# A change to a kernel

A Trainium2 kernel in raw Bass. Each change is traced through the code before it is run; then its result is given, and at the end why.

## The inputs

The reference program's inputs, by name, type and shape:

~~~text
x: float32 [2048, 256]
adj: float32 [2048, 2048]
L0_gnn_Wq: float32 [256, 2048]
L0_gnn_Wk: float32 [256, 2048]
L0_gnn_Wv: float32 [256, 2048]
L0_gnn_Wout: float32 [2048, 256]
L1_gnn_W1: float32 [256, 64]
L1_gnn_W2: float32 [64, 64]
L1_gnn_W3: float32 [256, 64]
L1_gnn_U1: float32 [2, 256, 256]
L1_gnn_U2: float32 [2, 256, 256]
L1_gnn_U3: float32 [2, 256, 256]
L1_gnn_gamma: float32 [256]
L1_gnn_beta: float32 [256]
L2_gnn_W: float32 [256, 256]
L2_gnn_b: float32 [256]
L3_gnn_weight: float32 [256, 256]
~~~

## The kernel

This version passes the check below. Parts that the changes do not touch are left out, as marked.

~~~python
from contextlib import ExitStack
import concourse.bass as bass
from concourse import mybir
F32 = mybir.dt.float32
F16 = mybir.dt.float16
BF16 = mybir.dt.bfloat16
I32 = mybir.dt.int32
U32 = mybir.dt.uint32
ALU = mybir.AluOpType
ACT = mybir.ActivationFunctionType
X = mybir.AxisListType.X
ABSMAX = bass.bass_isa.ReduceOp.absmax
ds = bass.ds
P = 128
N, D, HEADS = 2048, 256, 8
T = N // P
KC = D // P
CH = N // (N // HEADS)
ROWS = N // HEADS
BANK = 512
# ... lines 21 to 27 left out
A_SCALE = 64.0
X_SCALE = 1024.0
# ... lines 30 to 33 left out
L2_ROOM = 128.0
# ... lines 35 to 37 left out
class Chain:
    def __init__(self, engine, sem, base=0):
        self.engine, self.sem, self.base, self.n = engine, sem, base, 0
    def __call__(self, ins):
        self.note(ins)
        self.wait()
    def wait(self):
        self.engine.wait_ge(self.sem, self.base + self.n)
    def note(self, ins):
        self.n += 1
        ins.then_inc(self.sem, 1)
# ... lines 49 to 61 left out
def build(nc, a, out):
    g = ExitStack()
    def sb(stack, name, shape, dt=F32):
        return stack.enter_context(nc.sbuf_tensor(name, shape, dt))
    def ps(stack, name, shape, dt=F32):
        return stack.enter_context(nc.psum_tensor(name, shape, dt))
    with g:
        def phase(run, *args, **kwargs):
            own = []
            def sem(name):
                own.append(nc.alloc_semaphore(name))
                return own[-1]
            run(nc, sb, ps, sem, *args, **kwargs)
            nc.clear_and_free_semaphores(own)
            nc.all_engine_barrier()
        bias_d = nc.dram_tensor("bias_scratch", (T, P, N), F32, kind="Internal").ap()
        at_d = nc.dram_tensor("adjT_scratch", (T, P, 2 * N), F16, kind="Internal").ap()
        x_d = nc.dram_tensor("x_scratch", (P, T, D), F32, kind="Internal").ap()
        acc = sb(g, "acc", [P, T, D])
        ident = sb(g, "ident", [P, P])
        am = sb(g, "am", [P, 4])
        winv = sb(g, "winv", [P, 4])
        sc = sb(g, "sc", [P, 8])
# ... lines 85 to 90 stand in the diff
            hT_hi = sb(c, "hT_hi", [P, KC, N], F16)
# ... lines 92 to 110 stand in the diff
                QT, KT = sb(c1, "logit_q", [P, N]), sb(c1, "logit_k", [P, N])
# ... lines 112 to 118 stand in the diff
                phase(refresh, "u3", XA, XA, ident, halfp, weight=a["L1_gnn_U3"][1], onto=Y)
            AT = sb(c, "adjT", [P, T, 2, T, P], F16)
            W3, bb = sb(c, "l3_w", [P, KC, D]), sb(c, "l2_bias", [P, D])
            l2_out, l3_in, l3_out = sb(c, "l2_out", [P, 2, T]), sb(c, "l3_in", [P, T]), sb(c, "l3_out", [P, T])
            Hq = [sb(c, f"h_{n}", [P, T, D], F16) for n in ("hi", "lo")]
            phase(onward, a, Y, acc, x_d, at_d, AT, at_here, ident, halfp, gb, scales, wtop, W3, bb, l2_out, l3_in, l3_out, Hq)
            phase(last, AT, at_here, ident, ident16, halfp, W3, bb, acc, Y, Hq, l2_out, l3_in, l3_out, out)
        nc.clear_and_free_semaphores(at_here)
def setup(nc, sb, ps, sem, a, bias_d, acc, ident, am, winv, sc, halfp, WH, WL, hT_hi, hT_lo):
    w_loaded = [sem(f"{w}_loaded") for w in ("wq", "wk", "wv", "wout")]
    x_loaded, rest_loaded = sem("x_loaded"), sem("rest_loaded")
    dve, pool = sem("setup_dve"), sem("setup_pool")
    extremes, largest, powers, w_hi, stats_done = sem("extremes"), sem("largest"), sem("powers"), sem("w_hi"), sem("stats_done")
    rstd_done, centred, rectified, h_tp, h_hi, h_lo = (sem(s) for s in ("rstd_done", "centred", "rectified", "h_tp", "h_hi", "h_lo"))
    ident_made = sem("ident_made")
# ... lines 134 to 141 left out
        block = nc.Block()
        with block:
            @block.sync
            def _(sp):
                sp.dma_start(hx[:, :, :], a["x"].rearrange("(t p) d -> p t d", p=P)).then_inc(x_loaded, 16)
                for n, w in enumerate(("Wq", "Wk", "Wv")):
                    sp.dma_start(stage[n][:, :, :], a["L0_gnn_" + w].rearrange("(k p) n -> p k n", p=P)).then_inc(w_loaded[n], 16)
                sp.dma_start(wo[:, :, :], a["L0_gnn_Wout"].rearrange("(t p) d -> p t d", p=P)).then_inc(w_loaded[3], 16)
                sp.wait_ge(extremes, 1)
                for q in range(2):
                    sp.dma_start(acc[:, :, :].rearrange("p (c q) d -> p c q d", q=2)[:, :, q, :],
                                 nodes(a["x"])[:, :, q, :]).then_inc(rest_loaded, 16)
                sp.wait_ge(rest_loaded, 32)
# ... lines 155 to 204 left out
            def _(s):
                for t in range(T):
                    s.wait_ge(centred, t + 1)
                    nc.scalar.activation(hx[:, t, :], hx[:, t, :], ACT.Relu, scale=H_SCALE).then_inc(rectified, 1)
                s.wait_ge(powers, 1)
                for n in range(3):
                    nc.scalar.activation(WH[n][:, :, :], stage[n][:, :, :], ACT.Copy, scale=winv[:, n:n + 1]).then_inc(w_hi, 1)
                for b in range(2 * T // 4):
                    k, t0 = b % KC, b // KC * BANK
                    s.wait_ge(h_tp, b + 1)
                    nc.scalar.activation(hT_hi[:, k, t0:t0 + BANK], tp[b % 2][:, :], ACT.Copy).then_inc(h_hi, 1)
            @block.tensor
            def _(pe):
                pe.wait_ge(ident_made, 1)
                pe.wait_ge(rectified, T)
                for b in range(2 * T // 4):
                    k, t0 = b % KC, b // KC * 4
                    if b >= 2:
                        pe.wait_ge(h_lo, b - 1)
                    for t in range(4):
                        last = nc.tensor.transpose(tp[b % 2][:, t * P:(t + 1) * P], hx[:, t0 + t, k * P:(k + 1) * P], ident[:, :])
                    last.then_inc(h_tp, 1)
def adjacency(nc, sb, ps, sem, adj, bias_d, at_d, sc, ident, deg, row_mask):
    loaded = [sem(f"adj_loaded{u}") for u in range(4)]
    (copied, zeroed, made, dve, tposed, hi_done, lo_done, summed) = (
        sem("adj_" + s) for s in ("copied", "zeroed", "made", "dve", "tposed", "hi", "lo", "summed"))
    stored = [sem(f"bias_stored{q}") for q in range(2)]
    at_stored = [sem(f"at_stored{q}") for q in range(2)]
    rows = adj.rearrange("(q p c) m -> c q p m", q=2, p=P, c=CH)
    AHEAD = 4
    HALF = N // 2
    with ExitStack() as c:
        A = [sb(c, f"adj_rows{u}", [P, N]) for u in range(AHEAD)]
        W = [sb(c, f"adj_permuted{q}", [P, N]) for q in range(2)]
        E = sb(c, "adj_zero", [P, N])
# ... lines 240 to 245 left out
        block = nc.Block()
        with block:
            @block.sync
            def _(sp):
                def store(i, u):
                    n, q, turn = AHEAD * i + u, u % 2, 2 * i + u // 2
                    sp.wait_ge(made, n + 1 + FREE)
                    sp.dma_start(bias_d[ds(n, 1), :, :].rearrange("a p m -> p (a m)"), B[q][:, :]).then_inc(stored[q], 16)
                    sp.wait_ge(lo_done, 2 * n + 2 + 2 * FREE)
                    sp.dma_start(at_d[ds(n, 1), :, :].rearrange("a p m -> p (a m)"),
                                 AT[q][:, :, :, :].rearrange("p x m n -> p (x m n)")).then_inc(at_stored[q], 16)
                for u in range(AHEAD):
                    sp.dma_start(A[u][:, :], rows[u // 2, u % 2, :, :]).then_inc(loaded[u], 16)
                with sp.Fori(0, T // AHEAD) as i:
                    for u in range(AHEAD):
                        store(i, u)
                for q in range(2):
                    sp.wait_ge(stored[q], 16 * CH + 16)
                    sp.wait_ge(at_stored[q], 16 * CH + 16)
            @block.tensor
            def _(pe):
                with pe.Fori(0, T // AHEAD) as i:
                    for u in range(AHEAD):
                        n, q = AHEAD * i + u, u % 2
                        pe.wait_ge(loaded[u], 16 * i + 16)
                        rows_u = permuted(A[u][:, :])
                        for h in range(2):
                            pe.wait_ge(lo_done, 2 * n + h + 1)
                            for t in range(T // 2 * h, T // 2 * (h + 1)):
                                last = nc.tensor.transpose(TP[q][:, t * P:(t + 1) * P], rows_u[:, t // 2, t % 2 * P:(t % 2 + 1) * P], ident[:, :])
                            last.then_inc(tposed, 1)
# ... lines 277 to 299 left out
            def _(v):
# ... lines 301 to 309 left out
                with v.Fori(0, T // AHEAD) as i:
                    for u in range(AHEAD):
# ... lines 312 to 314 left out
                        nc.vector.tensor_scalar(E[:, :], W[q][:, :], 0.0, FAR, ALU.is_equal, ALU.mult).then_inc(zeroed, 1)
                        v.wait_ge(zeroed, n + 1)
                        v.wait_ge(stored[q], 16 * turn + 16)
                        nc.vector.scalar_tensor_tensor(out=B[q][:, :], in0=W[q][:, :], scalar=sc[:, 2:3], in1=E[:, :],
                                                       op0=ALU.mult, op1=ALU.add, accum_out=count[:, ds(n, 1)]).then_inc(made, 1)
# ... lines 320 to 326 left out
                link = Chain(v, dve)
                v.wait_ge(lo_done, 2 * T + 2 * FREE)
                nc.vector.tensor_reduce(deg[:, 1, :], col[:, :, :], X, ALU.add).then_inc(summed, 1)
                v.wait_ge(made, T + FREE)
                link(nc.vector.tensor_scalar(count[:, :], count[:, :], 1.0 / FAR, None, ALU.mult))
                link(nc.vector.scalar_tensor_tensor(out=row_mask[:, 1, 0:T], in0=count[:, :], scalar=0.5, in1=count[:, :],
                                                    op0=ALU.is_ge, op1=ALU.mult))
# ... lines 334 to 344 stand in the diff
    wo_rows = wout.rearrange("(h k p) d -> h p k d", k=KC, p=P)
    with ExitStack() as c:
        VT = [sb(c, f"vT_{n}", [P, KC, N], F16) for n in ("hi", "lo")]
        QT = [sb(c, f"qT_{n}", [P, KC, N], F16) for n in ("hi", "lo")]
        KT = [sb(c, f"kT_{n}", [P, KC, N], F16) for n in ("hi", "lo")]
        VW = [sb(c, f"vw_{n}", [P, T, D], F16) for n in ("hi", "lo")]
        WO = [sb(c, f"wo_{n}", [P, KC, D], F16) for n in ("hi", "lo")]
        wo_st = sb(c, "wo_stage", [P, KC, D])
        B = [sb(c, f"bias{n}", [P, N]) for n in range(2)]
        E = [sb(c, f"e{n}", [P, N]) for n in range(2)]
        EH, EL = (sb(c, f"e_{n}", [P, N], F16) for n in ("hi", "lo"))
# ... lines 356 to 361 stand in the diff
        bank = [L[b // 2][:, b % 2 * BANK:(b % 2 + 1) * BANK] for b in range(4)]
        kinds = [(1, KT), (0, QT), (2, VT), None]
        def m0(par): return small[:, par, 0:1]
        def m1(par): return small[:, par, 1:2]
        def nb(par): return small[:, par, 2:3]
        def ssum(par): return small[:, par, 3:4]
        def masked(par): return small[:, par, 4:5]
        def r(par): return small[:, par, 5:6]
        block = nc.Block()
        with block:
            @block.sync
            def _(sp):
                def bias(t, par):
                    sp.dma_start(B[par][:, :], bias_d[ds(t, 1), :, :].rearrange("a p m -> p (a m)")).then_inc(bias_par[par], 16)
                def turned(i, par):
                    sp.wait_ge(hi_s, i + 1)
                    sp.wait_ge(av_done, i - 1 + PT_FREE)
                    sp.sem_inc(ready, 1)
                    sp.dma_start_transpose(PT[par][0][:, :, :], EH[:, :]).then_inc(hi_turned, 16)
                    sp.wait_ge(lo_s, i + 1 + LO_FREE)
                    sp.sem_inc(ready, 1)
                    sp.dma_start_transpose(PT[par][1][:, :, :], EL[:, :]).then_inc(lo_turned, 16)
                def item(i, after, par):
                    sp.wait_ge(logits_read, 2 * i + 2 + READS_FREE)
                    bias(after, par)
                    turned(i, par)
                def items(h):
                    with sp.Fori(0, T // 2 - 1) as j:
                        for par in range(2):
# ... lines 391 to 406 stand in the diff
            def _(pe):
                def project(h, n):
                    kind = kinds[n]
# ... lines 410 to 437 left out
                def qk(i, t, first=None):
# ... lines 439 to 450 left out
                def av(i, par, h):
                    pe.wait_ge(vw_free, PER_VW * (h + 1) + VW_FREE)
                    pe.wait_ge(av_free, i + 1)
# ... lines 454 to 460 left out
                def items(h):
                    with pe.Fori(0, T // 2 - 1) as j:
                        for par in range(2):
                            t = 2 * j + par
                            qk(T * h + t + 2, t + 2)
# ... lines 466 to 471 stand in the diff
                with pe.Fori(0, HEADS - 1) as h:
                    items(h)
                    for n in range(3):
                        project(h + 1, n)
                    av(T * h + T - 2, 0, h)
                    qk(T * h + T, 0, h + 1)
                    av(T * h + T - 1, 1, h)
                    project(h + 1, 3)
                    qk(T * h + T + 1, 1)
                items(HEADS - 1)
                av(T * HEADS - 2, 0, HEADS - 1)
                av(T * HEADS - 1, 1, HEADS - 1)
            def batch(n, u, b):
                source = VP[b % 2][:, :] if kinds[n] is None else bank[b]
# ... lines 486 to 491 stand in the diff
                    s.wait_ge(maxed, i + 1)
                    nc.scalar.activation(masked(par), nb(par), ACT.Exp, bias=minus[:, 0:1], scale=1.0)
                    nc.scalar.activation(E[par][:, :], E[par][:, :], ACT.Exp, bias=nb(par), scale=sc[:, 0:1],
# ... lines 495 to 498 left out
                    nc.scalar.activation(EH[:, :], E[par][:, :], ACT.Copy, scale=P_SCALE).then_inc(hi_s, 1)
# ... lines 500 to 505 left out
                def begin(h):
                    s.wait_ge(wo_loaded, 16 * (h + 1))
                    nc.scalar.activation(WO[0][:, :, :], wo_st[:, :, :], ACT.Copy, scale=winv[:, 3:4]).then_inc(wo_hi_s, 1)
# ... lines 509 to 513 left out
                def items(h):
                    with s.Fori(0, T // 2 - 1) as j:
                        for par in range(2):
                            exp(T * h + 2 * j + par + 2, par)
# ... lines 518 to 523 left out
            def _(v):
                nc.vector.memset(minus[:, :], MASKED).then_inc(bank_free, BANKS_FREE)
                nc.vector.memset(small[:, :, :], 0.0).then_inc(wo_lo_s, 1)
                v.wait_ge(wo_lo_s, 1)
                v.wait_ge(bank_free, BANKS_FREE)
                nc.vector.memset(small[:, :, :], 0.0).then_inc(logits_read, READS_FREE)
                v.wait_ge(logits_read, READS_FREE)
                nc.vector.memset(small[:, :, :], 0.0).then_inc(vw_free, VW_FREE)
                v.wait_ge(vw_free, VW_FREE)
                nc.vector.memset(small[:, :, :], 0.0).then_inc(av_free, AV_FREE)
                v.wait_ge(av_free, AV_FREE)
                nc.vector.memset(small[:, :, :], 0.0).then_inc(av_done, PT_FREE)
# ... lines 536 to 541 stand in the diff
                def masks(t, par, link):
                    link.note(nc.vector.tensor_copy(small[:, par, 6:8], row_mask[:, :, ds(t, 1)].rearrange("p x a -> p (x a)")))
                def peak(i, t, par, half, link):
# ... lines 545 to 547 left out
                    link.note(nc.vector.tensor_copy(spare[:, half:half + 1], minus[:, :]))
# ... lines 549 to 552 left out
                def peaks(i, t, par, link):
# ... lines 554 to 557 left out
                    nc.vector.tensor_scalar(nb(par), m1(par), sc[:, 1:2], None, ALU.mult).then_inc(maxed, 1)
# ... lines 559 to 568 left out
                def add(i, t, par, link):
                    link.wait()
                    v.wait_ge(av_done, i + 1 + PT_FREE)
                    nc.vector.scalar_tensor_tensor(out=acc[:, ds(t, 1), :].rearrange("p a d -> p (a d)"), in0=AV[par][:, :], scalar=r(par),
                                                   in1=acc[:, ds(t, 1), :].rearrange("p a d -> p (a d)"),
                                                   op0=ALU.mult, op1=ALU.add).then_inc(av_free, 1)
# ... lines 575 to 579 left out
                            nc.vector.scalar_tensor_tensor(out=to[1], in0=source, scalar=VW_SCALE if n == 3 else 1.0, in1=to[0],
                                                           op0=ALU.mult, op1=ALU.subtract).then_inc(vw_free if n == 3 else bank_free, 1)
                def weights(h):
# ... lines 583 to 590 stand in the diff
                            i, t = T * h + 2 * j + par, 2 * j + par
                            lo(i + 1, 1 - par, link)
# ... lines 593 to 611 stand in the diff
                    evacuate(h + 1, 0)
                    lo(T * h + T - 1, 1, link)
# ... lines 614 to 618 left out
                    add(T * h + T - 1, T - 1, 1, link)
                    evacuate(h + 1, 3)
# ... lines 621 to 707 stand in the diff
    asked, powed, aimed, made, tp_s, xt_s, prod_s, cut_s, lo_s, dve = (
        sem("onw_" + s) for s in ("asked", "powed", "aimed", "made", "turned", "xT", "product", "cut", "lo", "dve"))
# ... lines 710 to 712 left out
    with ExitStack() as c:
        w2, wT = sb(c, "l2_w", [P, KC, D]), sb(c, "l2_wT", [P, KC, D])
        row, ones = sb(c, "l2_b_row", [1, D]), sb(c, "l2_ones", [1, P])
# ... lines 716 to 722 left out
        w_tp, bc = ps(c, "l2_tp", [P, BANK]), ps(c, "l2_bc", [P, D])
# ... lines 724 to 726 left out
        block = nc.Block()
        with block:
            @block.sync
            def _(sp):
                sp.dma_start(w2[:, :, :], a["L2_gnn_W"].rearrange("(k p) n -> p k n", p=P)).then_inc(w_loaded, 16)
                sp.dma_start(W3[:, :, :], a["L3_gnn_weight"].rearrange("(k p) n -> p k n", p=P)).then_inc(w_loaded, 16)
                sp.dma_start(row[:, :], a["L2_gnn_b"].rearrange("(a d) -> a d", a=1)).then_inc(w_loaded, 16)
                for b in range(QUADS):
                    sp.dma_start(add[:, QUAD * b:QUAD * (b + 1), :], shifted_d[:, QUAD * b:QUAD * (b + 1), :]).then_inc(x_here[b], 16)
                sp.wait_ge(w_loaded, 48)
                for b in range(QUADS):
                    sp.wait_ge(x_here[b], 16)
                for t in range(T):
                    sp.dma_start(AT[:, t, :, :, :].rearrange("p x m n -> p (x m n)"), at_d[t, :, :]).then_inc(at_here[t], 16)
            @block.gpsimd
            def _(pl):
                def power(n):
                    x, b = ASKS[n]
                    q = slice(QUAD * b, QUAD * (b + 1))
                    pl.wait_ge(asked, n + 1)
                    nc.gpsimd.tensor_tensor(rstd[:, x, q], rstd[:, x, q], halfp[:, q], ALU.pow).then_inc(powed, 1)
                for n in range(len(ASKS)):
                    power(n)
# ... lines 750 to 884 left out
def last(nc, sb, ps, sem, AT, at_here, ident, ident16, halfp, W3, bb, acc, spent, Hq, l2_out, l3_in, l3_out, out):
    biased, prod_s, added, asked, powed, aimed, made, tp_s, xt_s, u_s, hi_s, lo_s, sum_s, xs_s, final, stored, dve = (
# ... lines 887 to 891 left out
    with ExitStack() as c:
# ... lines 893 to 904 left out
        block = nc.Block()
        with block:
            @block.sync
            def _(sp):
                for t in range(T):
                    sp.wait_ge(final, t + 1)
                    sp.dma_start(nodes(out)[:, t // 2, t % 2, :], acc[:, t, :]).then_inc(stored, 16)
                sp.wait_ge(stored, 16 * T)
            @block.gpsimd
            def _(pl):
                def bias(tiles):
# ... lines 916 to 1007 left out
            def _(v):
# ... lines 1009 to 1019 left out
                def aim(b):
                    q = slice(QUAD * b, QUAD * (b + 1))
                    link.wait()
                    nc.vector.tensor_scalar(rstd[:, q], mv[:, q, 1], LN_EPS, None, ALU.add).then_inc(asked, 1)
                    v.wait_ge(powed, b + 1)
# ... lines 1025 to 1036 left out
                        remainder(t // QUAD - 1)
                remainder(QUADS - 1)
                for t in range(T):
# ... lines 1040 to 1049 stand in the diff
    with ExitStack() as c:
        if norm:
            stats, mv, rstd = sb(c, name + "_stats", [P, T, 6]), sb(c, name + "_mv", [P, T, 2]), sb(c, name + "_rstd", [P, T])
        if parts:
            rest = sb(c, name + "_rest", [P, T, D])
        if turn:
            xT = [sb(c, f"{name}_xT{n}", [P, KC, BANK]) for n in range(2)]
            TP = [[ps(c, f"{name}_tp{n}{k}", [P, BANK]) for k in range(KC)] for n in range(2)]
        if weight is not None:
            W = sb(c, name + "_w", [P, KC, D])
            U = [ps(c, f"{name}_u{n}", [P, BANK]) for n in range(2)]
        if logits is not None:
            w1, w2, w3, QT, KT = logits
            Q, K = ps(c, name + "_q", [64, BANK]), ps(c, name + "_k", [P, BANK])
# ... lines 1064 to 1069 stand in the diff
                    sp.dma_start(W[:, :, :], weight.rearrange("(k p) d -> p k d", p=P)).then_inc(w_loaded, 16)
            @block.gpsimd
            def _(pl):
                if norm:
                    pl.wait_ge(stats_done, 1)
                    nc.gpsimd.tensor_tensor(rstd[:, :], rstd[:, :], halfp[:, :], ALU.pow).then_inc(rstd_done, 1)
                if bias is not None:
                    for t in range(T):
                        pl.wait_ge(centred, t + 1)
                        nc.gpsimd.tensor_tensor(bias[0][:, t, :], bias[0][:, t, :], bias[1][:, :], ALU.add).then_inc(biased, 1)
            if turn:
                @block.tensor
                def _(pe):
                    def turned(b):
                        if norm:
                            pe.wait_ge(ready, QUAD * b + QUAD)
                        if b >= 2:
                            pe.wait_ge(xt_s, KC * (b - 1))
# ... lines 1088 to 1090 left out
                        last.then_inc(tp_s, 1)
                    def products(b):
                        pe.wait_ge(xt_s, KC * (b + 1))
                        x = xT[b % 2]
                        if weight is not None:
                            if b:
                                pe.wait_ge(u_read, QUAD * b)
# ... lines 1098 to 1101 left out
                        if logits is not None:
                            if b:
                                pe.wait_ge(q_read, 2 * b)
                            for o, w in ((Q, w1[:, :, :]), (K, w3x)):
                                for k in range(KC):
                                    last = nc.tensor.matmul(o[:, :], w[:, k, :], x[:, k, :], start=(k == 0), stop=(k == 1))
# ... lines 1108 to 1113 stand in the diff
                            products(b - 1)
                    products(QUADS - 1)
                    if logits is not None:
                        pe.wait_ge(q_read, 2 * QUADS)
                        for b in range(QUADS):
                            nc.tensor.matmul(TP[b // 2][b % 2][:, :], w2x, QT[0:64, b * BANK:(b + 1) * BANK],
                                             start=True, stop=True).then_inc(w2_s, 1)
            @block.scalar
            def _(s):
                for b in range(QUADS + 2):
                    if norm and b < QUADS:
                        for t in range(QUAD * b, QUAD * b + QUAD):
                            s.wait_ge(centred, t + 1)
                            nc.scalar.activation(dst[:, t, :], dst[:, t, :], ACT.Relu).then_inc(ready, 1)
                    if turn and 1 <= b <= QUADS:
                        s.wait_ge(tp_s, b)
                        if b >= 3:
                            s.wait_ge(prod_s, b - 2)
# ... lines 1132 to 1142 left out
            def _(v):
                link = Chain(v, dve)
                def read(b):
# ... lines 1146 to 1153 left out
                    if logits is not None:
                        nc.vector.tensor_copy(QT[0:64, b * BANK:(b + 1) * BANK], Q[:, :]).then_inc(q_read, 1)
                        nc.vector.tensor_copy(in_order(KT[:, :])[:, QUAD // 2 * b:QUAD // 2 * (b + 1), :, :],
                                              K[:, :].rearrange("d (c q p) -> d c q p", q=2, p=P)).then_inc(q_read, 1)
                def cut(b):
                    tiles = range(QUAD * b, QUAD * b + QUAD)
                    v.wait_ge(scaled, QUAD * b + QUAD)
                    for t in tiles:
                        link.note(nc.vector.tensor_copy(parts[0][:, t, :], rest[:, t, :]))
                    link.wait()
# ... lines 1164 to 1166 left out
                    if lo_gain is not None:
                        link.wait()
                        for t in tiles:
                            link.note(nc.vector.tensor_scalar(parts[1][:, t, :], rest[:, t, :], lo_gain, None, ALU.mult))
                if norm:
                    normalize_stats(nc, v, link, src, stats, mv)
                    nc.vector.tensor_scalar(rstd[:, :], mv[:, :, 1], LN_EPS, None, ALU.add).then_inc(stats_done, 1)
                    v.wait_ge(rstd_done, 1)
# ... lines 1175 to 1180 stand in the diff
                    if parts and b:
                        cut(b - 1)
                if parts:
                    cut(QUADS - 1)
                if logits is not None:
                    for b in range(QUADS):
                        v.wait_ge(w2_s, b + 1)
                        nc.vector.tensor_copy(QT[:, b * BANK:(b + 1) * BANK], TP[b // 2][b % 2][:, :]).then_inc(w2_read, 1)
def nucleus(nc, sb, ps, sem, name, QT, KT, parts, out, ident, diffusion):
    weights, at_d, scales, ident16, y, sc, Xp, Xf, Xb, step = diffusion
    jobs = [(Xp, 2)] if step == 0 else [(Xf, 1), (Xb, 1)]
    (u_loaded, hi_loaded, lo_loaded, s_prod, rsc_s, xs_s, parts_s, rest_cut, s_tp, s_xt, weighted, y_s) = (
        sem(f"{name}_{s}") for s in ("u_loaded", "at_hi", "at_lo", "s_product", "row_scales", "xs", "xs_hi", "xs_lo", "xs_turned",
                                     "xs_T", "weighted", "y"))
    (scores, peaked, exped, masked_s, rs_s, tp_s, hi_s, rest_s, lo_s, prod_s, out_s, minus_made) = (
        sem(f"{name}_{s}") for s in ("scores", "peaked", "exped", "masked", "kept_inverse", "turned", "hi", "rest", "lo", "product",
                                     "out", "minus_made"))
    (asked, flagged, pchain) = (sem(f"{name}_{s}") for s in ("asked", "flagged", "pool_chain"))
# ... lines 1199 to 1202 left out
    with ExitStack() as c:
# ... lines 1204 to 1212 left out
        small = sb(c, name + "_small", [P, 12, G])
        top, kept = sb(c, name + "_top", [P, G, 8]), sb(c, name + "_kept", [P, G, 8])
# ... lines 1215 to 1245 left out
        block = nc.Block()
        with block:
            @block.sync
            def _(sp):
                for n, u in enumerate(weights):
                    sp.dma_start(U[:, n, :, :], u.rearrange("(k p) d -> p k d", p=P)).then_inc(u_loaded, 16)
                for t in range(T):
                    if t:
                        sp.wait_ge(s_prod, len(jobs) * t)
                    sp.dma_start(AH[:, :, :].rearrange("p m n -> p (m n)"), at_d[t, :, 0:N]).then_inc(hi_loaded, 16)
                    sp.dma_start(AL[:, :, :].rearrange("p m n -> p (m n)"), at_d[t, :, N:2 * N]).then_inc(lo_loaded, 16)
            @block.tensor
            def _(pe):
# ... lines 1259 to 1290 left out
                def logits(g, k):
# ... lines 1292 to 1498 left out
            def _(pl):
                link = Chain(pl, pchain)
                def spread(n):
                    pl.wait_ge(asked, n)
                    link(nc.gpsimd.partition_all_reduce(got[:, :], ask[:, :], P, ABSMAX))
                    nc.gpsimd.tensor_copy(flag[:, :], got[:, :]).then_inc(flagged, 1)
                for n in range((9, 4)[step]):
                    spread(n + 1)
# ... lines 1507 to 1509 left out
                def link(ins):
                    v.drain()
# ... lines 1512 to 1892 left out
def finish(nc, sb, ps, sem, acc, out):
    stored = sem("out_stored")
    block = nc.Block()
    with block:
        @block.sync
        def _(sp):
            for q in range(2):
                sp.dma_start(nodes(out)[:, :, q, :], acc[:, :, :].rearrange("p (c q) d -> p c q d", q=2)[:, :, q, :]).then_inc(stored, 16)
            sp.wait_ge(stored, 32)
_INS = ["x", "adj", "L0_gnn_Wq", "L0_gnn_Wk", "L0_gnn_Wv", "L0_gnn_Wout", "L1_gnn_W1", "L1_gnn_W2", "L1_gnn_W3", "L1_gnn_U1",
        "L1_gnn_U2", "L1_gnn_U3", "L1_gnn_gamma", "L1_gnn_beta", "L2_gnn_W", "L2_gnn_b", "L3_gnn_weight"]
def kernel(**inputs):
# ... lines 1905 to 1910 left out
    for name in _INS:
        a = _np.ascontiguousarray(inputs[name])
        arrays[f"in_{name}_dram"] = a
        args[name] = nc.dram_tensor(f"in_{name}_dram", a.shape, _mybir.dt.from_np(a.dtype), kind="ExternalInput").ap()
# ... lines 1915 to 1918 left out
~~~

## The check

Each version is built for the chip and then run in the instruction-level simulator with its race detector on. The run must end, and the outputs must be finite and agree with the reference within bounds. A version can fail by a data race, a semaphore race, a deadlock, NaN or inf, wrong values, a read of memory that it has not written, or a refusal by the build. The simulator fills memory that was never written with NaN and refuses most reads of bytes that still belong to an earlier tile.

## Change 1, to the kernel above

~~~diff
--- before.py
+++ after.py
@@ -85,6 +85,10 @@
         halfp = sb(g, "halfp", [P, T])
         deg = sb(g, "deg", [P, 2, T])
         row_mask = sb(g, "row_mask", [P, 2, 2 * T])
+        scales = sb(g, "scales", [P, 4, T])
+        wtop = sb(g, "weight_tops", [P, 8])
+        ident16 = sb(g, "ident16", [P, P], BF16)
+        gb = sb(g, "gamma_beta", [P, 2, D])
         with ExitStack() as c:
             WH = [sb(c, f"w{n}_hi", [P, KC, N], F16) for n in "qkv"]
             WL = [sb(c, f"w{n}_lo", [P, KC, N], F16) for n in "qkv"]
@@ -92,19 +96,15 @@
             hT_lo = sb(c, "hT_lo", [P, KC, N], F16)
             phase(setup, a, bias_d, acc, ident, am, winv, sc, halfp, WH, WL, hT_hi, hT_lo)
             phase(adjacency, a["adj"], bias_d, at_d, sc, ident, deg, row_mask)
-            phase(attend, a["L0_gnn_Wout"], bias_d, acc, ident, winv, sc, WH, WL, hT_hi, hT_lo, row_mask)
+            phase(attend, a["L0_gnn_Wout"], bias_d, acc, ident, winv, sc, WH, WL, hT_hi, hT_lo, row_mask,
+                  (a, deg, scales, ident16, halfp, gb, x_d, wtop))
         at_here = [nc.alloc_semaphore(f"adjT_here{t}") for t in range(T)]
-        scales = sb(g, "scales", [P, 4, T])
-        wtop = sb(g, "weight_tops", [P, 8])
-        ident16 = sb(g, "ident16", [P, P], BF16)
         with ExitStack() as c:
-            gb = sb(c, "gamma_beta", [P, 2, D])
             Y = sb(c, "y", [P, T, D])
             XA = acc
             with ExitStack() as c1:
                 w1, w3 = sb(c1, "w1", [P, KC, 64]), sb(c1, "w3", [P, KC, 2, 64])
                 w2 = sb(c1, "w2", [64, 2, 64])
-                phase(prepare, a, deg, scales, ident, ident16, halfp, w1, w2, w3, gb, sc, acc, Y, x_d, wtop)
                 Xp = [sb(c1, f"x_{n}", [P, T, D], F16) for n in ("hi", "lo")]
                 Xf = [sb(c1, f"xf_{n}", [P, T, D], F16) for n in ("hi", "lo")]
                 Xb = [sb(c1, f"xb_{n}", [P, T, D], F16) for n in ("hi", "lo")]
@@ -112,7 +112,7 @@
                 for step in range(2):
                     X_ = (Y, XA)[step]
                     phase(refresh, f"qk{step}", acc if step == 0 else XA, X_, ident, halfp, norm=(step == 0),
-                          logits=(w1, w2, w3, QT, KT), parts=Xp, rows=X_SCALE)
+                          logits=(w1, w2, w3, QT, KT), raw=[a["L1_gnn_" + w] for w in ("W1", "W2", "W3")], parts=Xp, rows=X_SCALE)
                     phase(nucleus, f"nuc{step}", QT, KT, Xp, XA, ident,
                           ([a["L1_gnn_U1"][step], a["L1_gnn_U2"][step]] + [a["L1_gnn_U3"][0]] * step, at_d, scales, ident16, Y, sc,
                            Xp, Xf, Xb, step))
@@ -334,11 +334,15 @@
                 link(nc.vector.tensor_scalar(row_mask[:, 0, 0:T], row_mask[:, 1, 0:T], 0.0, FAR, ALU.is_equal, ALU.mult))
                 link(nc.vector.tensor_scalar(row_mask[:, 0, 0:T], row_mask[:, 0, 0:T], sc[:, 3:4], None, ALU.add))
                 link(nc.vector.tensor_copy(row_mask[:, :, T], row_mask[:, :, 0]))
-def attend(nc, sb, ps, sem, wout, bias_d, acc, ident, winv, sc, WH, WL, hT_hi, hT_lo, row_mask):
+def attend(nc, sb, ps, sem, wout, bias_d, acc, ident, winv, sc, WH, WL, hT_hi, hT_lo, row_mask, later):
     (wo_loaded, wo_hi_s, wo_lo_s, proj, proj_hi, bank_free, vw_free, scores, logits_read, bias_loaded, maxed, exped,
      hi_s, lo_s, hi_turned, lo_turned, av_done, av_free, chain, ready) = (sem("att_" + s) for s in (
         "wo_loaded", "wo_hi", "wo_lo", "proj", "proj_hi", "bank_free", "vw_free", "scores", "logits_read", "bias_loaded", "maxed",
         "exped", "hi", "lo", "hi_turned", "lo_turned", "av_done", "av_free", "chain", "ready"))
+    a, deg, scales, ident16, halfp, gb, x_d, wtop = later
+    raw_here, params_here, x_stored, vec, bases, powed, ratios, largest, spread, shifted_s = (sem("later_" + s) for s in (
+        "raw_weights", "params", "x_stored", "vec", "bases", "powed", "ratios", "largest", "spread", "shifted"))
+    SHIFT_RING = 2
     bias_par = [bias_loaded, sem("att_bias_loaded1")]
     BANKS_FREE, VW_FREE, READS_FREE, AV_FREE, PT_FREE, LO_FREE = 4, 2, 4, 2, 2, 1
     PER_HEAD, KQV, PER_VW = 32, 24, 8
@@ -356,6 +360,12 @@
         PT = [[sb(c, f"pT{q}_{n}", [P, T, P], F16) for n in ("hi", "lo")] for q in range(2)]
         small = sb(c, "att_small", [P, 2, 8])
         minus, spare = sb(c, "minus", [P, 1]), sb(c, "att_spare", [P, 2])
+        raw = [E[1][:, n * BANK:(n + 1) * BANK].rearrange("p (k n) -> p k n", k=KC) for n in range(2)]
+        row, ones = E[1][0:1, 2 * BANK:3 * BANK], E[1][0:1, 3 * BANK:3 * BANK + P]
+        base = E[1][:, 3 * BANK + P:3 * BANK + P + 2 * T].rearrange("p (a t) -> p a t", a=2)
+        ratio = E[1][:, 3 * BANK + P + 2 * T:3 * BANK + P + 3 * T]
+        zero, top = sb(c, "deg_zero", [P, T]), sb(c, "tops", [P, 8])
+        shifted = wo_st
         L = [ps(c, f"logits{n}", [P, 2 * BANK]) for n in range(2)]
         VP = [ps(c, f"vw_ps{n}", [P, BANK]) for n in range(2)]
         AV = [ps(c, f"av{n}", [P, D]) for n in range(2)]
@@ -391,16 +401,37 @@
                             item(T * h + 2 * j + par, 2 * j + par + 2, par)
                     for par in range(2):
                         item(T * h + T - 2 + par, par, par)
+                def store(t):
+                    sp.wait_ge(shifted_s, t + 1)
+                    sp.dma_start(x_d[:, t, :], shifted[:, t % SHIFT_RING, :]).then_inc(x_stored, 16)
+                def last_items():
+                    for t in range(T):
+                        i = T * (HEADS - 1) + t
+                        if t < T - 2:
+                            item(i, t + 2, t % 2)
+                        else:
+                            item(i, t % 2, t % 2)
+                        if t >= 4:
+                            store(t - 4)
+                    for t in range(T - 4, T):
+                        store(t)
+                def later_loads():
+                    for n, w in enumerate(("L3_gnn_weight", "L2_gnn_W")):
+                        sp.dma_start(raw[n], a[w].rearrange("(k p) n -> p k n", p=P)).then_inc(raw_here, 16)
+                    sp.dma_start(row[:, 0:D], a["L1_gnn_gamma"].rearrange("(a d) -> a d", a=1)).then_inc(params_here, 16)
+                    sp.dma_start(row[:, D:2 * D], a["L1_gnn_beta"].rearrange("(a d) -> a d", a=1)).then_inc(params_here, 16)
                 def weights(h):
                     sp.wait_ge(wo_lo_s, h + 1)
                     sp.dma_start(wo_st[:, :, :], wo_rows[ds(h, 1), :, :, :].rearrange("a p k d -> p (a k) d")).then_inc(wo_loaded, 16)
                 weights(0)
                 bias(0, 0)
                 bias(1, 1)
+                later_loads()
                 with sp.Fori(0, HEADS - 1) as h:
                     weights(h + 1)
                     items(h)
-                items(HEADS - 1)
+                last_items()
+                sp.wait_ge(x_stored, 16 * (T + SHIFT_RING))
                 for par in range(2):
                     sp.wait_ge(bias_par[par], 16 * (HEADS * T // 2 + 1))
             @block.tensor
@@ -466,6 +497,11 @@
                             av(T * h + t, par, h)
                 for n in range(3):
                     project(0, n)
+                pe.wait_ge(params_here, 32)
+                pe.wait_ge(vec, 1)
+                for n in range(2):
+                    last = nc.tensor.matmul(AV[n][:, :], ones, row[:, n * D:(n + 1) * D], start=True, stop=True)
+                last.then_inc(spread, 1)
                 qk(0, 0, 0)
                 project(0, 3)
                 qk(1, 1)
@@ -486,6 +522,14 @@
                 return source.rearrange("p (a b) -> p a b", a=2), [
                     VW[x][:, ds(2 * (4 * u + b), 2), :] if kinds[n] is None else kinds[n][1][x][:, :, ds((4 * u + b) * ROWS, ROWS)]
                     for x in range(2)]
+            @block.gpsimd
+            def _(pl):
+                pl.wait_ge(bases, 1)
+                for n in range(2):
+                    power = nc.gpsimd.tensor_tensor(scales[:, 2 + n, :], base[:, n, :], halfp[:, :], ALU.pow)
+                power.then_inc(powed, 1)
+                pl.wait_ge(ratios, 1)
+                nc.gpsimd.partition_all_reduce(top[:, 4:7], top[:, 0:3], P, ABSMAX).then_inc(largest, 1)
             @block.scalar
             def _(s):
                 def exp(i, par):
@@ -536,6 +580,8 @@
                 v.wait_ge(av_done, PT_FREE)
                 nc.vector.memset(small[:, :, :], 0.0).then_inc(lo_s, LO_FREE)
                 v.wait_ge(lo_s, LO_FREE)
+                nc.vector.memset(small[:, :, :], 0.0).then_inc(x_stored, 16 * SHIFT_RING)
+                v.wait_ge(x_stored, 16 * SHIFT_RING)
                 for turned in (hi_turned, lo_turned):
                     nc.vector.memset(small[:, :, :], 0.0).then_inc(turned, 16)
                     v.wait_ge(turned, 16)
@@ -583,8 +629,48 @@
                     v.wait_ge(wo_hi_s, h + 1)
                     nc.vector.scalar_tensor_tensor(out=WO[1][:, :, :], in0=wo_st[:, :, :], scalar=winv[:, 3:4], in1=WO[0][:, :, :],
                                                    op0=ALU.mult, op1=ALU.subtract).then_inc(wo_lo_s, 1)
+                vlink = Chain(v, vec)
+                def degree_terms():
+                    vlink(nc.vector.memset(ones, 1.0))
+                    vlink(nc.vector.tensor_scalar(ident16[:, :], ident[:, :], A_SCALE, None, ALU.mult))
+                    vlink(nc.vector.tensor_scalar(scales[:, 0:2, :], deg[:, :, :], 1.0, 1e-12, ALU.add, ALU.max))
+                    vlink(nc.vector.reciprocal(scales[:, 0:2, :], scales[:, 0:2, :]))
+                    vlink.note(nc.vector.scalar_tensor_tensor(out=ratio, in0=deg[:, 0, :], scalar=1.0, in1=scales[:, 1, :],
+                                                              op0=ALU.add, op1=ALU.mult))
+                    vlink.note(nc.vector.tensor_scalar(base[:, 0, :], deg[:, 0, :], 1e-8, None, ALU.add))
+                    vlink(nc.vector.tensor_scalar(zero[:, :], deg[:, 0, :], 1.0, 0.0, ALU.add, ALU.is_equal))
+                    nc.vector.scalar_tensor_tensor(out=base[:, 1, :], in0=deg[:, 0, :], scalar=1.0, in1=zero[:, :],
+                                                   op0=ALU.add, op1=ALU.add).then_inc(bases, 1)
+                def weight_tops():
+                    v.wait_ge(raw_here, 32)
+                    for n in range(2):
+                        vlink.note(nc.vector.tensor_reduce(top[:, 4 + n:5 + n], raw[n], mybir.AxisListType.XY, ALU.max, apply_absolute_value=True))
+                    vlink.note(nc.vector.tensor_reduce(top[:, 0:1], ratio, X, ALU.max))
+                    vlink.wait()
+                    nc.vector.tensor_scalar(top[:, 1:3], top[:, 4:6], 1e-30, None, ALU.max).then_inc(ratios, 1)
+                    v.wait_ge(powed, 1)
+                def gamma_beta():
+                    v.wait_ge(spread, 1)
+                    for n in range(2):
+                        vlink.note(nc.vector.tensor_copy(gb[:, n, :], AV[n][:, :]))
+                    vlink.wait()
+                def shift(i, t, par):
+                    v.wait_ge(av_free, i + 1 + AV_FREE)
+                    v.wait_ge(x_stored, 16 * t + 16)
+                    nc.vector.tensor_tensor(shifted[:, par, :], acc[:, ds(t, 1), :].rearrange("p a d -> p (a d)"), gb[:, 1, :],
+                                            ALU.add).then_inc(shifted_s, 1)
+                def tops_apart():
+                    vlink(nc.vector.tensor_scalar(zero[:, :], zero[:, :], -1.0, 1.0, ALU.mult, ALU.add))
+                    vlink.note(nc.vector.tensor_tensor(scales[:, 3, :], scales[:, 3, :], zero[:, :], ALU.mult))
+                    v.wait_ge(largest, 1)
+                    vlink(nc.vector.tensor_scalar(top[:, 4:7].bitcast(U32), top[:, 4:7].bitcast(U32), 0x7F800000, None, ALU.bitwise_and))
+                    vlink.note(nc.vector.tensor_scalar(wtop[:, 0:1], top[:, 5:6], 1.0 / 64.0, None, ALU.mult))
+                    vlink.note(nc.vector.tensor_scalar(wtop[:, 1:2], top[:, 6:7], L2_ROOM, None, ALU.mult))
+                    vlink(nc.vector.tensor_scalar(sc[:, 7:8], top[:, 4:5], 1.0 / X_SCALE, None, ALU.mult))
+                    vlink.note(nc.vector.reciprocal(wtop[:, 2:4], wtop[:, 0:2]))
+                    vlink.note(nc.vector.reciprocal(sc[:, 6:7], sc[:, 7:8]))
                 LINKS = 6
-                def items(h):
+                def items(h, ends=False):
                     with v.Fori(0, T // 2 - 1) as j:
                         link = Chain(v, chain, 10 + h * (LINKS * T) + j * (2 * LINKS))
                         for par in range(2):
@@ -593,19 +679,25 @@
                             peaks(i + 2, t + 2, par, link)
                             add(i, t, par, link)
                             masks(t + 3, 1 - par, link)
+                            if ends:
+                                shift(i, t, par)
                     return Chain(v, chain, 10 + h * (LINKS * T) + (T - 2) * LINKS)
+                degree_terms()
                 weights(0)
                 for n in range(3):
                     evacuate(0, n)
+                gamma_beta()
                 link = Chain(v, chain)
                 masks(0, 0, link)
                 link.wait()
                 peaks(0, 0, 0, link)
                 masks(1, 1, link)
                 evacuate(0, 3)
+                weight_tops()
                 lo(0, 0, link)
                 peaks(1, 1, 1, link)
                 masks(2, 0, link)
+                tops_apart()
                 with v.Fori(0, HEADS - 1) as h:
                     link = items(h)
                     weights(h + 1)
@@ -621,87 +713,12 @@
                     lo(T * h + T, 0, link)
                     peaks(T * h + T + 1, 1, 1, link)
                     masks(2, 0, link)
-                link = items(HEADS - 1)
+                link = items(HEADS - 1, ends=True)
                 lo(T * HEADS - 1, 1, link)
                 add(T * HEADS - 2, T - 2, 0, link)
+                shift(T * HEADS - 2, T - 2, 0)
                 add(T * HEADS - 1, T - 1, 1, link)
-def prepare(nc, sb, ps, sem, a, deg, scales, ident, ident16, halfp, w1, w2, w3, gb, sc, acc, shifted, x_d, wtop):
-    loaded, stored, dve, bases, powed, vec_done, spread, ratios, largest, beta_in, gb_in, w_loaded = (sem("prep_" + s) for s in (
-        "loaded", "stored", "dve", "bases", "powed", "vec", "spread", "ratios", "largest", "beta", "gamma_beta", "w_loaded"))
-    with ExitStack() as c:
-        row = sb(c, "gamma_beta_row", [1, 2 * D])
-        ones = sb(c, "ones_row", [1, P])
-        base = sb(c, "deg_base", [P, 2, T])
-        zero = sb(c, "deg_zero", [P, T])
-        ratio, top = sb(c, "deg_ratio", [P, T]), sb(c, "tops", [P, 8])
-        last_w = [sb(c, f"l{n}_raw", [P, KC, D]) for n in (3, 2)]
-        bc = ps(c, "gamma_beta_ps", [P, 2 * D])
-        block = nc.Block()
-        with block:
-            @block.sync
-            def _(sp):
-                for n, w in enumerate(("L3_gnn_weight", "L2_gnn_W")):
-                    sp.dma_start(last_w[n][:, :, :], a[w].rearrange("(k p) n -> p k n", p=P)).then_inc(w_loaded, 16)
-                sp.dma_start(row[:, 0:D], a["L1_gnn_gamma"].rearrange("(a d) -> a d", a=1)).then_inc(loaded, 16)
-                sp.dma_start(row[:, D:2 * D], a["L1_gnn_beta"].rearrange("(a d) -> a d", a=1)).then_inc(loaded, 16)
-                sp.dma_start(w1[:, :, :], a["L1_gnn_W1"].rearrange("(k p) n -> p k n", p=P)).then_inc(loaded, 16)
-                for n in range(2):
-                    sp.dma_start(w3[:, :, n, :], a["L1_gnn_W3"].rearrange("(k p) n -> p k n", p=P)).then_inc(loaded, 16)
-                    sp.dma_start(w2[:, n, :], a["L1_gnn_W2"]).then_inc(loaded, 16)
-                for b in range(4):
-                    sp.wait_ge(beta_in, 4 * b + 4)
-                    sp.dma_start(x_d[:, 4 * b:4 * b + 4, :], shifted[:, 4 * b:4 * b + 4, :]).then_inc(stored, 16)
-                sp.wait_ge(loaded, 16 * 7)
-                sp.wait_ge(stored, 64)
-            @block.vector
-            def _(v):
-                link = Chain(v, dve)
-                link(nc.vector.memset(ones[:, :], 1.0))
-                link(nc.vector.tensor_scalar(ident16[:, :], ident[:, :], A_SCALE, None, ALU.mult))
-                link(nc.vector.tensor_scalar(scales[:, 0:2, :], deg[:, :, :], 1.0, 1e-12, ALU.add, ALU.max))
-                link(nc.vector.reciprocal(scales[:, 0:2, :], scales[:, 0:2, :]))
-                link(nc.vector.scalar_tensor_tensor(out=ratio[:, :], in0=deg[:, 0, :], scalar=1.0, in1=scales[:, 1, :],
-                                                    op0=ALU.add, op1=ALU.mult))
-                v.wait_ge(w_loaded, 32)
-                for n in range(2):
-                    link.note(nc.vector.tensor_reduce(top[:, 4 + n:5 + n], last_w[n][:, :, :], mybir.AxisListType.XY, ALU.max, apply_absolute_value=True))
-                link.note(nc.vector.tensor_reduce(top[:, 0:1], ratio[:, :], X, ALU.max))
-                link.wait()
-                nc.vector.tensor_scalar(top[:, 1:3], top[:, 4:6], 1e-30, None, ALU.max).then_inc(ratios, 1)
-                link(nc.vector.tensor_scalar(base[:, 0, :], deg[:, 0, :], 1e-8, None, ALU.add))
-                link(nc.vector.tensor_scalar(zero[:, :], deg[:, 0, :], 1.0, 0.0, ALU.add, ALU.is_equal))
-                nc.vector.scalar_tensor_tensor(out=base[:, 1, :], in0=deg[:, 0, :], scalar=1.0, in1=zero[:, :],
-                                               op0=ALU.add, op1=ALU.add).then_inc(bases, 1)
-                v.wait_ge(powed, 1)
-                link(nc.vector.tensor_scalar(zero[:, :], zero[:, :], -1.0, 1.0, ALU.mult, ALU.add))
-                nc.vector.tensor_tensor(scales[:, 3, :], scales[:, 3, :], zero[:, :], ALU.mult).then_inc(vec_done, 1)
-                v.wait_ge(spread, 1)
-                nc.vector.tensor_copy(gb[:, :, :].rearrange("p a d -> p (a d)"), bc[:, :]).then_inc(gb_in, 1)
-                v.wait_ge(gb_in, 1)
-                for t in range(T):
-                    nc.vector.tensor_tensor(shifted[:, t, :], acc[:, t, :], gb[:, 1, :], ALU.add).then_inc(beta_in, 1)
-                v.wait_ge(loaded, 16 * 7)
-                nc.vector.tensor_scalar(w3[:, :, :, :], w3[:, :, :, :], 0.5, None, ALU.mult).then_inc(vec_done, 1)
-                v.wait_ge(largest, 1)
-                link(nc.vector.tensor_scalar(top[:, 4:7].bitcast(U32), top[:, 4:7].bitcast(U32), 0x7F800000, None, ALU.bitwise_and))
-                link.note(nc.vector.tensor_scalar(wtop[:, 0:1], top[:, 5:6], 1.0 / 64.0, None, ALU.mult))
-                link.note(nc.vector.tensor_scalar(wtop[:, 1:2], top[:, 6:7], L2_ROOM, None, ALU.mult))
-                link(nc.vector.tensor_scalar(sc[:, 7:8], top[:, 4:5], 1.0 / X_SCALE, None, ALU.mult))
-                link.note(nc.vector.reciprocal(wtop[:, 2:4], wtop[:, 0:2]))
-                nc.vector.reciprocal(sc[:, 6:7], sc[:, 7:8]).then_inc(vec_done, 1)
-            @block.gpsimd
-            def _(pl):
-                pl.wait_ge(bases, 1)
-                for n in range(2):
-                    last = nc.gpsimd.tensor_tensor(scales[:, 2 + n, :], base[:, n, :], halfp[:, :], ALU.pow)
-                last.then_inc(powed, 1)
-                pl.wait_ge(ratios, 1)
-                nc.gpsimd.partition_all_reduce(top[:, 4:7], top[:, 0:3], P, ABSMAX).then_inc(largest, 1)
-            @block.tensor
-            def _(pe):
-                pe.wait_ge(loaded, 16 * 7)
-                pe.wait_ge(dve, 1)
-                nc.tensor.matmul(bc[:, :], ones[:, :], row[:, :], start=True, stop=True).then_inc(spread, 1)
+                shift(T * HEADS - 1, T - 1, 1)
 def onward(nc, sb, ps, sem, a, src, add, shifted_d, at_d, AT, at_here, ident, halfp, gb, scales, wtop, W3, bb, l2_out, l3_in, l3_out, Hq):
     w_loaded, turned_w, copied_w, rows_done, one = (sem("onw_" + s) for s in ("w_loaded", "turned_w", "copied_w", "rows", "one"))
     x_here = [sem(f"onw_x_here{b}") for b in range(4)]
@@ -1040,10 +1057,10 @@
                     v.wait_ge(xs_s, t + 1)
                     nc.vector.tensor_tensor(acc[:, t, :], acc[:, t, :], xs[:, t % QUAD, :], ALU.add).then_inc(final, 1)
 def refresh(nc, sb, ps, sem, name, src, dst, ident, halfp, norm=False, weight=None, onto=None, logits=None,
-            parts=None, rows=None, bias=None, lo_gain=None):
-    (stats_done, rstd_done, dve, centred, ready, tp_s, xt_s, prod_s, u_read, q_s, q_read, w_loaded, scaled, biased, w2_s, w2_read) = (
+            raw=None, parts=None, rows=None, bias=None, lo_gain=None):
+    (stats_done, rstd_done, dve, centred, ready, tp_s, xt_s, prod_s, u_read, q_s, q_read, w_loaded, scaled, biased, w2_s, w2_read, halved) = (
         sem(f"{name}_{s}") for s in ("stats_done", "rstd_done", "dve", "centred", "ready", "turned", "xT", "product", "u_read",
-                                     "qk", "qk_read", "w_loaded", "scaled", "biased", "w2", "w2_read"))
+                                     "qk", "qk_read", "w_loaded", "scaled", "biased", "w2", "w2_read", "halved"))
     QUAD = 4
     QUADS = T // QUAD
     turn = weight is not None or logits is not None
@@ -1064,6 +1081,13 @@
             w2x, w3x = w2[:, :, :].rearrange("p a n -> p (a n)"), w3[:, :, :, :].rearrange("p k a n -> p k (a n)")
         block = nc.Block()
         with block:
+            if norm:
+                @block.sync
+                def _(sp):
+                    sp.dma_start(w1[:, :, :], raw[0].rearrange("(k p) n -> p k n", p=P)).then_inc(w_loaded, 16)
+                    for n in range(2):
+                        sp.dma_start(w3[:, :, n, :], raw[2].rearrange("(k p) n -> p k n", p=P)).then_inc(w_loaded, 16)
+                        sp.dma_start(w2[:, n, :], raw[1]).then_inc(w_loaded, 16)
             if weight is not None:
                 @block.sync
                 def _(sp):
@@ -1108,6 +1132,8 @@
                         last.then_inc(prod_s, 1)
                     if weight is not None:
                         pe.wait_ge(w_loaded, 16)
+                    if norm:
+                        pe.wait_ge(halved, 1)
                     for b in range(QUADS):
                         turned(b)
                         if b:
@@ -1175,6 +1201,9 @@
                     for t in range(T):
                         nc.vector.tensor_scalar(dst[:, t, :], src[:, t, :], mv[:, t, 0:1], rstd[:, t:t + 1],
                                                 ALU.subtract, ALU.mult).then_inc(centred, 1)
+                        if t == 0:
+                            v.wait_ge(w_loaded, 16 * 5)
+                            nc.vector.tensor_scalar(w3[:, :, :, :], w3[:, :, :, :], 0.5, None, ALU.mult).then_inc(halved, 1)
                 for b in range(QUADS):
                     if turn:
                         read(b)
~~~

### Trace

1. Hunks in order.
- Top level: `scales`, `wtop`, `ident16`, `gb` are allocated before `attend`; the `prepare` phase goes; `attend` gains a tuple; `refresh` gains `raw`.
- `attend` header: ten semaphores, `SHIFT_RING = 2`; `raw`, `row`, `ones`, `base`, `ratio` become views of `E[1]`; new `zero`, `top`; `shifted = wo_st`.
- SP: `later_loads`, `store`, `last_items`, final wait on `x_stored`.
- PE: two matmuls into `AV[0]`, `AV[1]`. Pool: two powers and an all-reduce.
- DVE: `x_stored` seeded with 32; `degree_terms`, `gamma_beta`, `weight_tops`, `tops_apart`, and `shift` in the last head.
- `refresh`: loads `w1`, `w2`, `w3`, halves `w3`, PE waits on `halved`.

2. Space. In `attend`, bytes per partition: `acc` 16384, WH/WL 49152, hT 16384, VT/QT/KT 49152, VW 16384, WO and `wo_st` 4096, B and E 32768, EH/EL 8192, PT 16384, together 208896. Small old tiles: `ident` 512, `am` 16, `winv` 16, `sc` 32, `halfp` 64, `deg` 128, `row_mask` 256, `att_small` 64, `minus` and `spare` 12, making 1100. New: `scales` 256, `wtop` 32, `ident16` 256, `gb` 2048, `zero` 64, `top` 32, making 2688. The sum is 212684. The Trainium skill gives about 208 KiB usable, 212992. Rounding the 16-, 8- and 4-byte tiles up to 32 adds 84 bytes. It fits, narrowly.

3. Do the `E[1]` views overlap, or outlive their bytes? Columns: raw 0–1023, row 1024–1535, ones 1536–1663, base 1664–1695, ratio 1696–1711, out of 2048. The first ordinary use of `E[1]` shown is `peaks(1, 1, 1, link)`, after `weight_tops()`. By then `v.wait_ge(spread, 1)` has covered PE's reads of `row` and `ones`, `v.wait_ge(powed, 1)` covers Pool's reads of `base`, and `vlink.wait()` covers the reductions of `raw` and `ratio`. No overlap in time.

4. Can `av(0, 0, 0)` overwrite `AV[0]` before `gamma_beta` has copied it? `av_free` is seeded with 2, so `pe.wait_ge(av_free, i + 1)` is no guard. `pe.wait_ge(vw_free, PER_VW * (h + 1) + VW_FREE)` needs 10, and the eight beyond the seed come from `evacuate(0, 3)`, later on DVE than the `vlink.wait()` that closes `gamma_beta`. That wait is the guard.

5. Pool chain: `bases` is raised by the write of `base[:, 1, :]`, issued after a `vlink` that waited for `base[:, 0, :]`. `ratios` follows the wait on all three reductions; the all-reduce overwrites `top[:, 4:7]` only after the instruction that read `top[:, 4:6]` completes. `tops_apart` waits on `largest`. These are ordered.

6. `wo_st` as a ring: the last load is `weights(7)`, in the SP loop at h = 6. Both readers finish (`wo_hi_s` waited by DVE, `wo_lo_s` raised by DVE itself) before head 7. The reuse does not meet a weight load.

7. Is the ring depth consistent with the lag of SP's stores? DVE waits with `v.wait_ge(x_stored, 16 * t + 16)`, from the seed of 32.
- t = 0 needs 16: met.
- t = 1 needs 32: met.
- t = 2 needs 48: the transfer of `store(0)` must have raised the semaphore.

In `last_items`, `store(t - 4)` stands after `item`, under `if t >= 4`. So `store(0)` is issued after the whole of item t = 4, i = 116.

8. What does item 116 need? `item` waits `logits_read >= 2 * 116 + 2 + 4`, the reads of `peaks(116)`. DVE does those in iteration t = 2 (`peaks(i + 2, ...)` with i = 114), before `shift`. Then `turned(116, 0)` waits `hi_s >= 117` and `av_done >= 117`. The seed of 2 plus av(0) to av(114) gives 117, and `add(114)` has already waited for that. Then it waits `lo_s >= 116 + 1 + LO_FREE` = 118.

9. Who brings `lo_s` to 118? The seed is 1. The body of `lo` is left out, but the wait `i + 1 + LO_FREE` fits one increment for each item. Calls: `lo(0)` before the head loop, `lo(T * h + T)` = `lo(112)` at the end of h = 6, then `lo(i + 1)` in each iteration of the last `items`: t = 0 gives 113, t = 1 gives 114, t = 2 gives 115. At `shift(114, 2, 0)` the count is 1 + 116 = 117. The next, `lo(116)`, is at t = 3, behind `shift` in the same DVE stream.

10. So DVE at t = 2 waits for `store(0)`. SP, inside item 116, waits for `lo(116)` before it reaches `store(0)`. DVE issues `lo(116)` only after that shift. Could another increment break this? `x_stored` is raised only by the seed and by `store`; SP's stream is in program order, and no other queue issues `store`. The cycle closes on every schedule. A first trip does not show it, because t = 0 and t = 1 live on the seed.

11. Remaining places. Several stores share `x_stored`, so a count of 48 could mix two transfers in flight, a weakness the Trainium skill warns of; execution never gets there. In `refresh`, the loads of `w1`, `w2`, `w3` total 80 on `w_loaded`; DVE waits 80 before halving, and PE waits `halved` before any product. Step 1 has `norm=False` and reuses the loaded weights. The removed waits of `prepare` have counterparts: `spread`, `powed`, `ratios`, `largest`.

12. Weighing: the views of `E[1]`, the PSUM reuse and the space all close. The cycle between the two-slot ring and the four-item store lag is certain, in the last head at t = 2, before any store has been issued. The forecast is a hang there, with DVE on `x_stored` and SP on `lo_s`.

Verdict before the run: it deadlocks (chance of passing: 4 in 100).

### Result

The version deadlocked.

~~~text
DeadlockException: Deadlock detected!
simulate(): machine quiescent with 9 timeline(s) still parked — deadlock:
  Core 0: DVE waits for SP, SP waits for DVE.
  The program has branches, so an instruction said to be still to come may never run.
  Core 0: DVE is stuck at I-5352 (TensorTensor, kernel.py:660): later_x_stored (Sem122) is 32 and must be >= 48. SP I-1065 (DMACopy, kernel.py:406) would add 16, but comes 2 instructions after I-1062, where SP is stuck; 15 more instructions would add to it.
  Core 0: SP is stuck at I-1062 (EventSemaphore, just before kernel.py:393): att_lo (Sem113) is 117 and must be >= 118. DVE I-5289 (TensorScalarPtr, kernel.py:608) adds 1 on each pass of its loop, and DVE is stuck in that loop at I-5352; 2 more instructions would add to it.
  Core 0: ACT is stuck at I-4365 (Activation, kernel.py:537): att_maxed (Sem110) is 117 and must be >= 118. DVE I-5325 (TensorScalarPtr, kernel.py:604) adds 1 on each pass of its loop, and DVE is stuck in that loop at I-5352; 1 more instruction would add to it.
  Core 0: PL is stuck at I-5456 (EventSemaphore, just before kernel.py:75): barrier_Pool_Activation_PE_DVE_SP_gather (Sem96) is 0 and must be >= 4. ACT I-5447 (Drain) would add 1, but comes 8 instructions after I-4365, where ACT is stuck; 63 more instructions would add to it.
  Core 0: PE is stuck at I-21620 (FusedRegOps, just before kernel.py:479): att_logits_read (Sem108) is 238
~~~

## Trying a fix

Steps 7 to 10 found it: DVE at t = 2 has `later_x_stored` 32 of 48, SP in item 116 has `att_lo` 117 of 118. `store(0)` must follow item 115, a lag of three. Step 11's shared count needs each store ordered after its predecessor's completion, above all in the tail.

~~~diff
--- before.py
+++ after.py
@@ -404,4 +404,5 @@
                 def store(t):
                     sp.wait_ge(shifted_s, t + 1)
+                    sp.wait_ge(x_stored, 16 * (t + SHIFT_RING))
                     sp.dma_start(x_d[:, t, :], shifted[:, t % SHIFT_RING, :]).then_inc(x_stored, 16)
                 def last_items():
@@ -412,7 +413,7 @@
                         else:
                             item(i, t % 2, t % 2)
-                        if t >= 4:
-                            store(t - 4)
-                    for t in range(T - 4, T):
+                        if t >= 3:
+                            store(t - 3)
+                    for t in range(T - 3, T):
                         store(t)
                 def later_loads():
~~~

`shift` at t needs stores up to t - 2; the last follows item t + 1, whose `lo` already precedes that shift. The new wait equals the count that `shift` at t + 1 needs, so each store's increments come after those counted, in the tail too. All 16 stores still reach 288. The added wait needs only earlier stores. The main risk is a fault in `refresh` or the later phases, which the run never reached. Chance of passing: 85 in 100.

The patched version passed the check.

The run confirms the two hunks together, neither alone; the patched version was not run on a chip. It cures the cycle. "must follow item 115" is too strong for the lag: after item 114 also breaks the cycle. "needs each store ordered after its predecessor's completion" is too strong as well. Up to `store(12)` the new wait asks for nothing that the earlier shifts have not already waited for, since the `lo` that SP waited for comes after `shift(t + 1)`. `store(13)` and `store(14)` need it: without it, their increments could fill the counts for which `shift` at 14 and 15 wait. `store(15)` does not need it, since only the final wait follows and that one counts every store. The change stays whole.

## Why change 1 failed

Each engine's stream runs in order, so a ring of two slots needs `store(t - 2)` issued before SP blocks on anything that DVE does after `shift(t)`. The rule comes from the code. Before the change `prepare` ran after `attend` and had a slot for every tile.

A chip would likely hang too (not run): the Trainium skill, in its page on debugging hangs, names unsatisfiable semaphore waits as a cause.

The trace in hindsight. Steps 7 to 10 decided it, and they hold.

Steps 3, 4 and 9 lean on partly omitted bodies (`peaks`, `evacuate`, `lo`); for step 9 the printed count confirms one increment per item. The build went through, so the space sum of step 2 was no obstacle.

Step 11 is wrong that a count of 48 could mix two transfers: SP issues `store(1)` only after a wait for a `lo` that DVE does after `shift` at t = 2 has passed its wait for 48. With the lag of three, sharing `x_stored` is a weakness only in the tail, for the shifts at 14 and 15, which the failing run did not reach. The patched version keeps the one semaphore but lets each store start only when its predecessors have completed. The views of `E[1]` and the early `AV` matmuls remain in it and passed.

To carry over. When a store is moved into another engine's item loop, compare its lag with the ring depth, and check that no wait ahead of the store needs work that the producer does after its own wait on that store; seeds hide this for the first trips.
